# A change to a kernel

A Trainium2 kernel in raw Bass. Each change is traced through the code before it is run; then its result is given, and at the end why.

## The inputs

From the reference program:

~~~python
kernel_name = 'mk_decoder_postln_d1_seqx_r8_18f8ac'
~~~

The reference program's inputs, by name, type and shape:

~~~text
x: float32 [4, 256, 256]
ctx_1024: float32 [4, 256, 128]
L0_attn_wq: float32 [256, 256]
L0_attn_wk: float32 [256, 256]
L0_attn_wv: float32 [256, 256]
L0_attn_wo: float32 [256, 256]
L0_attn_rel_pos: float32 [127, 8]
L0_xattn_in_proj_w: float32 [256, 128]
L0_xattn_conv_w: float32 [256, 1, 4]
L0_xattn_conv_b: float32 [256]
L0_xattn_x_proj_w: float32 [40, 256]
L0_xattn_dt_proj_w: float32 [256, 8]
L0_xattn_dt_proj_b: float32 [256]
L0_xattn_A_log: float32 [256, 16]
L0_xattn_D: float32 [256]
L0_ffn_Wr: float32 [256, 4]
L0_ffn_br: float32 [4]
L0_ffn_Wg: float32 [4, 256, 1024]
L0_ffn_Wu: float32 [4, 256, 1024]
L0_ffn_Wd: float32 [4, 1024, 256]
~~~

## The kernel

This version passes the check below. Parts that the changes do not touch are left out, as marked.

~~~python
from contextlib import ExitStack
import concourse.bass as bass
from concourse import mybir
F32 = mybir.dt.float32
BF16 = mybir.dt.bfloat16
F16 = mybir.dt.float16
I32 = mybir.dt.int32
U32 = mybir.dt.uint32
ALU = mybir.AluOpType
ACT = mybir.ActivationFunctionType
AX = mybir.AxisListType
P = 128
BATCH, SEQ, DM = 4, 256, 256
TOK = BATCH * SEQ
TT = TOK // P
KT = DM // P
HEADS, DH = 32, 8
HALF = 512
DC = 128
STATES, TAPS, RANK = 16, 4, 8
# ... lines 21 to 24 left out
QUADS = HEADS // 4
VW = DH + 1
SPREAD = 2 * SEQ - 1
EXPERTS, DFF = 4, 1024
FT = DFF // P
SLOTS = TT + EXPERTS - 1
EPS = 1e-5
# ... lines 32 to 38 stand in the diff
    with ExitStack() as stack:
        def sb(name, shape, dt=F32):
            return stack.enter_context(nc.sbuf_tensor(name, shape, dt))
        def sem(name):
            return stack.enter_context(nc.semaphore(name))
        def dram(name, shape, dt):
            return nc.dram_tensor(name, shape, dt, kind="Internal").ap()
# ... lines 46 to 52 stand in the diff
        woT = sb("woT", [P, KT, DM])
        vaug = sb("vaug", [P, TT, HEADS, VW])
# ... lines 55 to 57 left out
        yT = sb("yT", [P, KT, TOK])
        wr_s = sb("wr_s", [P, KT, EXPERTS])
        br_s = sb("br_s", [P, EXPERTS])
        stats = sb("stats", [P, TT, 6])
        mv = sb("mv", [P, TT, 2])
        rstd = sb("rstd", [P, TT])
        nwt = sb("nwt", [P, TT])
        veps = sb("veps", [P, TT])
        ARENA = 41 * 1024
        arena = sb("arena", [P, ARENA])
        top = [0]
        def carve(cols, *shape, dt=F32, rows=P):
            a = arena[0:rows, top[0]:top[0] + cols]
            top[0] += cols
            assert top[0] <= ARENA, top[0]
            if dt != F32:
                a = a.bitcast(dt)
            if len(shape) == 2:
                a = a.rearrange("p (a b) -> p a b", a=shape[0])
            if len(shape) == 3:
                a = a.rearrange("p (a b c) -> p a b c", a=shape[0], b=shape[1])
            return a
        stacks = [carve(HEADS // 2 * SEQ // 2, HEADS // 2, SEQ, dt=BF16) for _ in range(4)]
        qst, kst = stacks[0::2], stacks[1::2]
        stacks_top = top[0]
        prob = [carve(4 * SEQ) for _ in range(4)]
        ctxS = [carve(QUADS * SEQ, QUADS, SEQ) for _ in range(2)]
        ctxn = carve(DM)
        ctxnT = carve(KT * P, KT, P)
        negm = [carve(2 * HEADS, 2, HEADS) for _ in range(2)]
# ... lines 88 to 93 stand in the diff
        wg_s = carve(EXPERTS * KT * DFF)
# ... lines 95 to 101 stand in the diff
        dtu = carve(KT * TOK, KT, TOK)
        bc3 = carve(TOK, 2, TOK, dt=BF16, rows=96)
        sel = carve(STATES * P // 2, STATES, P, dt=BF16, rows=96)
# ... lines 105 to 113 stand in the diff
        ctxT = carve(TOK)
        top[0] = stacks_top
# ... lines 116 to 129 left out
        assert top[0] <= weights_at - 256
        top[0] = weights_at
# ... lines 132 to 138 stand in the diff
        top[0] = weights_at
        spt = carve(KT * TOK, KT, TOK)
        top[0] = dtu_at
        wT = carve(3 * KT * DM, 3 * KT, DM)
        inw = carve(KT * DC, KT, DC)
        inwT = carve(DM)
        assert top[0] <= dtu_at + KT * TOK
# ... lines 146 to 158 stand in the diff
        gate_w = carve(TT)
        oh = carve(TT * EXPERTS, TT, EXPERTS)
# ... lines 161 to 165 left out
        thr = carve(TT)
# ... lines 167 to 170 left out
        ones32 = carve(32)
        pos = carve(TT)
        slot_no = carve(SLOTS)
        e_cmp = carve(SLOTS)
        e_of = carve(SLOTS)
        e_int = carve(SLOTS, dt=I32)
# ... lines 177 to 197 stand in the diff
        ld_w = sem("ld_w")
        ld_misc = sem("ld_misc")
        consts = sem("consts")
# ... lines 201 to 204 left out
        u_ready = sem("u_ready")
        split_ready = sem("split_ready")
# ... lines 207 to 218 stand in the diff
        dve_mark = sem("dve_mark")
# ... lines 220 to 226 stand in the diff
        diag_out = sem("diag_out")
        hank_in = sem("hank_in")
# ... lines 229 to 236 left out
        b_scores = sem("b_scores")
        p_ready = sem("p_ready")
        pv_done = sem("pv_done")
        pv_out = sem("pv_out")
        tail_pe = sem("tail_pe")
        tail_dve = sem("tail_dve")
# ... lines 243 to 265 stand in the diff
        ge_ready = sem("ge_ready")
        h_ready = sem("h_ready")
# ... lines 268 to 295 left out
        def _(sp):
# ... lines 297 to 335 left out
            def send_max(b):
                sp.wait_ge(m_ready, b + 1)
                for hh in range(2):
                    sp.dma_start(qst[b % 2][64 * hh + ROWS:64 * hh + ROWS + 1, :, :],
                                 negmT[16 * hh:16 * hh + 16, :]).then_inc(m_in, 16)
            for b in range(2):
                sp.wait_ge(ones_rows, b + 1)
# ... lines 343 to 345 left out
            sp.wait_ge(scan_in, 1)
            sp.wait_ge(split_ready, BATCH)
            def load_gate_up(dst, src, e):
# ... lines 349 to 372 stand in the diff
            g = nc.gpsimd
            order = [0]
            def link(ins):
                order[0] += 1
                ins.then_inc(pool_order, 1)
                pool.wait_ge(pool_order, order[0])
            link(g.memset(identf[:, :], 0.0))
            g.affine_select(out=identf[:, :], in_=identf[:, :], compare_op=ALU.not_equal, fill=1.0, base=0,
                            pattern=[[-1, P]], channel_multiplier=1).then_inc(consts, 1)
# ... lines 382 to 385 left out
            g.affine_select(out=flip[:, :], in_=flip[:, :], compare_op=ALU.not_equal, fill=1.0, base=-(P - 1),
                            pattern=[[1, P]], channel_multiplier=1)
            link(g.memset(sel, 0.0))
            for k in range(3):
                link(g.affine_select(out=sel, in_=sel, compare_op=ALU.not_equal, fill=1.0, base=-32 * k,
                                     pattern=[[-1, STATES], [0, P]], channel_multiplier=1))
            g.memset(vaug[:, :, :, DH:VW], 1.0)
            link(g.memset(rows_s[:, :, :], 0.0))
            for buf in range(2):
                if buf:
                    pool.wait_ge(pe_fill, F_Q)
                for lo in (32, 96):
                    ins = g.memset(kst[buf][lo:lo + 32, :, :], 1.0)
                    link(ins)
# ... lines 400 to 405 stand in the diff
                    wait_evac(pool, F_C + b // 2)
                link(g.tensor_copy(bc3[:, :, cols], bcf[:, :, cols]))
                link(g.tensor_tensor(bcf[:, :, cols], bcf[:, :, cols], bc3[:, :, cols], ALU.subtract))
                link(g.tensor_copy(bc3[32:64, :, cols], bcf[32:64, :, cols]))
                link(g.tensor_copy(bc3[64:96, :, cols], bcf[64:96, :, cols]))
                link(g.tensor_tensor(bc3[64:96, :, cols], bcf[64:96, :, cols], bc3[64:96, :, cols], ALU.subtract))
# ... lines 412 to 447 stand in the diff
            def begin(j):
                if j >= 8:
                    wait_evac(pe, j - 8)
                return j % 8
            pe.wait_ge(consts, 1)
# ... lines 453 to 523 left out
            project_u(F_C, xpC, 96)
            wait_evac(pe, FILLS - 1)
# ... lines 526 to 532 stand in the diff
                    last = mm(ps[:, 4 + m % 2, i * SEQ:(i + 1) * SEQ], sel[:, n, :],
                              bc3[:, i, b * SEQ:(b + 1) * SEQ], start=True, stop=True)
                last.then_inc(bc_ready, 1)
            pe.wait_ge(hank_ready, 1)
            def scores_a(b, pair, qt, n):
                bank = n % 2
                hh, h0 = pair // 8, 2 * pair % 16
# ... lines 540 to 548 left out
            def scores_b(b, qd, kt, pr):
# ... lines 550 to 552 left out
                hh, h0 = qd // 4, 4 * qd % 16
# ... lines 554 to 577 left out
            def misc_begin():
                if misc[0]:
                    pe.wait_ge(tail_dve, misc[0])
                misc[0] += 1
            def turn_max(b):
                pe.wait_ge(a_max, 32 * (b + 1))
                misc_begin()
                for qt in range(KT):
                    last = nc.tensor.transpose(ps[0:HEADS, 7, qt * P:(qt + 1) * P], negm[b % 2][:, qt, :],
                                               identf[:, :])
                last.then_inc(tail_pe, 1)
            def tail(b, step):
                qt, k = step // 4, step % 4
                if k < 2:
                    pe.wait_ge(pv_out, QUADS * (b + 1) + 1)
                misc_begin()
                if k < 2:
                    for i in range(4):
                        last = nc.tensor.transpose(ps[:, 7, i * P:(i + 1) * P],
                                                   ctxS[b % 2][:, 4 * k + i, qt * P:(qt + 1) * P], identf[:, :])
                elif k == 2:
                    for i in range(KT):
                        last = nc.tensor.transpose(ps[:, 7, i * P:(i + 1) * P], ctxn[:, i * P:(i + 1) * P],
                                                   identf[:, :])
                else:
                    for i in range(KT):
# ... lines 604 to 609 stand in the diff
                    scores_a(*unit)
            turn_max(0)
            spread(0)
            for b in range(BATCH):
                pe.wait_ge(m_in, 32 * (b + 1))
                for qd in range(QUADS):
                    if qd in (0, 4) and b + 1 < BATCH:
                        pe.wait_ge(stack_in[(b + 1) % 2][qd // 4], 16 * 12 * ((b + 1) // 2 + 1))
                    for i in range(4):
# ... lines 619 to 622 left out
                            scores_a(*unit)
# ... lines 624 to 658 stand in the diff
            mm(ps[:, 5, 0:EXPERTS * TT], ltri, oh_cols, start=True, stop=True)
            mm(ps[:, 6, 0:EXPERTS * TT], ones_b, oh_cols, start=True, stop=True).then_inc(count_pe, 1)
# ... lines 661 to 680 stand in the diff
                            last = mm(ps[:, b0 + fh, :], xcur[:, k, :],
                                      w[:, bass.ds((e * KT + k) * DFF + fh * HALF, HALF)], start=(k == 0), stop=(k == KT - 1))
                last.then_inc(gu_done, 1)
            def turn_h(s):
                pe.wait_ge(h_ready, s + 1)
                for f in range(FT):
                    last = nc.tensor.transpose(ps[:, 4 + f // 4, (f % 4) * P:(f % 4 + 1) * P],
                                               hcur[:, f * P:(f + 1) * P], identf[:, :])
                last.then_inc(ht_pe, 1)
            def down(s, e):
                pe.wait_ge(ht_ready, s + 1)
                pe.wait_ge(z_ready, s + 1)
                for f in range(FT):
                    last = mm(ps[:, 6, 0:DM], hT[:, f, :], wd_s[:, bass.ds((e * FT + f) * DM, DM)], start=(f == 0),
                              stop=(f == FT - 1))
# ... lines 696 to 707 stand in the diff
            A = nc.scalar.activation
# ... lines 709 to 711 left out
            for j in range(2):
                bank = filled(F_CTX + j)
                A(ctxT[:, j * HALF:(j + 1) * HALF], ps[:, bank, :], ACT.Copy).then_inc(act_evac, 1)
            bank = filled(F_DTW)
            A(dtwT, ps[0:RANK, bank, 0:DM], ACT.Copy).then_inc(act_evac, 1)
            act.wait_ge(consts, 2)
# ... lines 718 to 756 left out
            for j in range(4):
                bank = filled(F_V + j)
                A(vaug[:, 2 * j:2 * j + 2, :, 0:DH].rearrange("p t h d -> p (t h) d"),
                  ps[:, bank, :].rearrange("p (h d) -> p h d", d=DH), ACT.Copy).then_inc(act_evac, 1)
            for i, f in enumerate((F_B, F_C)):
                for hf in range(2):
                    bank = filled(f + hf)
                    A(bcf[:, i, hf * HALF:(hf + 1) * HALF], ps[0:96, bank, :], ACT.Copy).then_inc(act_evac, 1)
            def decay(m):
                b, n = m // STATES, m % STATES
                act.wait_ge(scanned, m + 1 if m >= 4 else 4)
                for k in range(KT):
                    A(dA[m % 4][:, k, 1:SEQ], dts[:, k, b * SEQ + 1:(b + 1) * SEQ], ACT.Exp,
                      scale=acol[:, k, n:n + 1]).then_inc(da_ready, 1)
# ... lines 771 to 776 stand in the diff
                if slot >= 2:
                    act.wait_ge(pv_done, slot - 1)
                A(prob[2 * (slot % 2) + kt][:, pr * HALF:(pr + 1) * HALF], ps[:, 2 + n % 2, :],
# ... lines 780 to 817 stand in the diff
            put_hT(SLOTS - 1)
        @block.vector
        def _(dve):
            v = nc.vector
            order = [0]
            def link(ins):
                order[0] += 1
                ins.then_inc(dve_order, 1)
                dve.wait_ge(dve_order, order[0])
            R = RANK + 2 * STATES
            dve.wait_ge(consts, 2)
# ... lines 829 to 888 left out
            dve.sem_inc(pv_out, 1)
            dve.sem_inc(scan_in, 1)
            def inject(m):
                b = m // STATES
                dve.wait_ge(bc_ready, m + 1)
                v.tensor_tensor(dBu[m % 2], dtu[:, :, b * SEQ:(b + 1) * SEQ],
                                ps[:, 4 + m % 2, 0:SEQ].rearrange("p (o l) -> p o l", o=1)
                                .broadcast_to([P, KT, SEQ]), ALU.mult).then_inc(dbu_ready, 1)
            def scan(m):
# ... lines 898 to 922 stand in the diff
                dve.wait_ge(tail_pe, misc[0])
            def put_max(b):
                misc_filled()
                if b:
                    dve.wait_ge(m_in, 32 * b)
                link(v.tensor_scalar_mul(negmT, ps[0:HEADS, 7, 0:SEQ], -1.0))
                dve.sem_inc(m_ready, 1)
                dve.sem_inc(tail_dve, 1)
            def tail(b, step):
                qt, k = step // 4, step % 4
                misc_filled()
                if k < 2:
                    quad = ps[:, 7, :].rearrange("p (h c) -> p h c", c=32)
                    link(v.reciprocal(rcp.rearrange("p (h o) -> p h o", o=1), quad[:, :, DH:VW]))
                    v.tensor_tensor(ctxn[:, k * P:(k + 1) * P].rearrange("p (h d) -> p h d", d=DH),
                                    quad[:, :, 0:DH],
                                    rcp.rearrange("p (h o) -> p h o", o=1).broadcast_to([P, 16, DH]),
                                    ALU.mult).then_inc(tail_dve, 1)
                elif k == 2:
                    v.tensor_copy(ctxnT.rearrange("p k t -> p (k t)"), ps[:, 7, 0:DM]).then_inc(tail_dve, 1)
                else:
                    t = 2 * b + qt
                    v.tensor_tensor(xres[:, t, :], xres[:, t, :], ps[:, 7, 0:DM], ALU.add).then_inc(tail_dve, 1)
# ... lines 946 to 951 stand in the diff
            put_max(0)
            for b in range(BATCH):
                for qd in range(QUADS):
                    for i in range(4):
# ... lines 956 to 958 left out
                        for unit in quarter(a_units(b + 1, qd), i):
# ... lines 960 to 1021 stand in the diff
            link(v.tensor_tensor(lg, lg, lmax3, ALU.subtract))
# ... lines 1023 to 1026 left out
                link(v.tensor_tensor(run, run, oh[:, :, e], ALU.max))
            dve.sem_inc(oh_ready, 1)
# ... lines 1029 to 1036 stand in the diff
            link(v.tensor_copy(total.rearrange("p e t -> p (e t)"), ps[:, 6, 0:EXPERTS * TT]))
            for e in range(EXPERTS):
# ... lines 1039 to 1053 left out
            for t in range(TT):
                v.tensor_scalar(onehot[t], iota16, pos[:, t:t + 1], None, ALU.is_equal).then_inc(hot_ready, 1)
            link(v.tensor_scalar(e_of, slot_no, tile0[:, 1:2], None, ALU.is_ge))
            for e in range(2, EXPERTS):
                link(v.scalar_tensor_tensor(out=e_of, in0=slot_no, scalar=tile0[:, e:e + 1], in1=e_of,
# ... lines 1059 to 1072 stand in the diff
                    ins.then_inc(row_order, 1)
# ... lines 1074 to 1080 stand in the diff
                step(v.bn_aggr(mv[:, 0, :], stats[:, 0, :]))
                dve.sem_inc(z_ready, 1)
# ... lines 1083 to 1089 left out
                v.tensor_scalar(row, zrow, mv[:, 0, 0:1], rs, ALU.subtract, ALU.mult).then_inc(row_ready, 1)
            dve.sem_inc(row_ready, 1)
# ... lines 1092 to 1117 left out
~~~

## The check

Each version is built for the chip and then run in the instruction-level simulator with its race detector on. The run must end, and the outputs must be finite and agree with the reference within bounds. A version can fail by a data race, a semaphore race, a deadlock, NaN or inf, wrong values, a read of memory that it has not written, or a refusal by the build. The simulator fills memory that was never written with NaN and refuses most reads of bytes that still belong to an earlier tile.

## Change 1, to the kernel above

~~~diff
--- before.py
+++ after.py
@@ -32,7 +32,6 @@
 LOG1P = [1.0, -0.499998927, 0.333297104, -0.249516159, 0.196632743, -0.152696669, 0.105436236, -0.0563736148,
          0.0195425283, -0.00317605701]
 RSQRT_SEED = 0x5F3759DF
-XW = DM + 4
 FAR = 2048
 def decoder_layer(nc, x, ctx_in, wq, wk, wv, wo, rel_pos, in_proj_w, conv_w, conv_b, x_proj_w, dt_proj_w,
                   dt_proj_b, A_log, D, Wr, br, Wg, Wu, Wd, out):
@@ -46,7 +45,7 @@
         diag_d = dram("diag_d", (1, SPREAD), F32)
         qp_d = [dram(f"qp{i}_d", (DM, TOK), BF16) for i in range(3)]
         kp_d = [dram(f"kp{i}_d", (DM, TOK), BF16) for i in range(3)]
-        x2_d = dram("x2_d", (TOK, XW), F32)
+        x2_d = dram("x2_d", (TOK, DM), F32)
         xres = sb("xres", [P, TT, DM])
         identf = sb("identf", [P, P])
         flip = sb("flip", [P, P], F16)
@@ -88,6 +87,7 @@
         negmT = carve(SEQ // 2, dt=BF16, rows=HEADS)
         rcp = carve(16)
         acol = carve(KT * STATES, KT, STATES)
+        lg = carve(TT * EXPERTS, TT, EXPERTS)
         weights_at = stacks_top + 4096 + 4096 + 1024
         assert top[0] <= weights_at
         top[0] = weights_at
@@ -95,7 +95,7 @@
         wu_s = carve(EXPERTS * KT * DFF)
         wd_s = carve(EXPERTS * FT * DM)
         weights_end = top[0]
-        late_at = weights_at + EXPERTS * KT * DFF + 2 * KT * DFF
+        late_at = weights_at + (EXPERTS + 1) * KT * DFF
         top[0] = late_at
         dts = carve(KT * TOK, KT, TOK)
         dtu_at = top[0]
@@ -105,9 +105,14 @@
         tiles_at = top[0]
         dA = [carve(HALF, KT, SEQ) for _ in range(4)]
         dBu = [carve(HALF, KT, SEQ) for _ in range(2)]
-        hst = [carve(HALF, KT, SEQ) for _ in range(2)]
-        prod = [carve(HALF, KT, SEQ) for _ in range(4)]
-        assert top[0] <= weights_end
+        hst = [carve(HALF, KT, SEQ) for _ in range(4)]
+        crow = [carve(SEQ) for _ in range(2)]
+        gate_at = weights_end - 3 * KT * SEQ
+        assert top[0] <= gate_at and gate_at >= weights_end - FT * DM
+        top[0] = gate_at
+        sg = carve(KT * SEQ, KT, SEQ)
+        gated = carve(KT * SEQ, KT, SEQ)
+        x2T = carve(KT * SEQ, KT, SEQ)
         top[0] = stacks_top // 2
         w_raw = carve(4 * KT * DM, 4 * KT, DM)
         ctx_tok = carve(TT * DC, TT, DC)
@@ -132,7 +137,6 @@
         xin = carve(KT * BATCH * PB, KT, BATCH, PB)
         u = carve(KT * TOK, KT, TOK)
         ta = carve(KT * TOK, KT, TOK)
-        tb = carve(KT * TOK, KT, TOK)
         bcf = carve(2 * TOK, 2, TOK, rows=96)
         dtlow = carve(TOK, rows=RANK)
         assert top[0] <= late_at
@@ -146,13 +150,9 @@
         top[0] = tiles_at
         rest = [carve(KT * TOK, KT, TOK) for _ in range(2)]
         xT = carve(KT * TOK, KT, TOK)
+        tb = carve(KT * TOK, KT, TOK)
         assert top[0] <= weights_end
         top[0] = 0
-        sg = carve(TT * DM, TT, DM)
-        gated = carve(TT * DM, TT, DM)
-        x2T = carve(KT * TOK, KT, TOK)
-        x2 = carve(TT * XW, TT, XW)
-        lg = carve(TT * EXPERTS, TT, EXPERTS)
         ex = carve(TT * EXPERTS, TT, EXPERTS)
         lmax = carve(TT)
         lsum = carve(TT)
@@ -177,21 +177,20 @@
         idx = carve(SLOTS, dt=U32)
         ltri = carve(P // 2, dt=BF16)
         ones_b = carve(P // 2, dt=BF16)
-        tokid = carve(TT, dt=F16)[:, 0:TT]
+        tokg = carve(2 * TT * 2, TT, 4, dt=F16)
+        gslot = carve(SLOTS)
         iota16 = carve(SLOTS * P // 2, dt=F16)
-        assert top[0] <= weights_at, (top[0], weights_at)
-        top[0] = 0
+        assert top[0] <= stacks_top // 2
+        top[0] = stacks_top // 2
         onehot = [carve(SLOTS * P // 2, dt=F16) for _ in range(TT)]
-        assert top[0] <= 3 * TT * DM
-        rows_s = sb("rows_s", [P, SLOTS, XW])
-        top[0] = 0
-        xsT = carve(KT * SLOTS * P, KT, SLOTS * P)
+        xrow = carve(DM)
         xcur = carve(KT * P, KT, P)
         ge = carve(DFF)
         hcur = carve(DFF)
         hT = carve(FT * P, FT, P)
         zrow = carve(DM)
         assert top[0] <= weights_at
+        rows_s = sb("rows_s", [P, SLOTS, DM])
         ps = stack.enter_context(nc.psum_tensor("ps", [P, 8, HALF], F32))
         ld_ctx = sem("ld_ctx")
         ld_x = sem("ld_x")
@@ -207,12 +206,13 @@
         dbu_ready = sem("dbu_ready")
         row_order = sem("row_order")
         sp_exp = sem("sp_exp")
+        c_ready = sem("c_ready")
+        hc_ready = sem("hc_ready")
         a_exp = sem("a_exp")
         scan_in = sem("scan_in")
         bc_ready = sem("bc_ready")
         da_ready = sem("da_ready")
         scanned = sem("scanned")
-        prod_ready = sem("prod_ready")
         y_added = sem("y_added")
         pe_mark = sem("pe_mark")
         act_mark = sem("act_mark")
@@ -220,7 +220,6 @@
         dve_order = sem("dve_order")
         act_order = sem("act_order")
         pool_order = sem("pool_order")
-        mixer_done = sem("mixer_done")
         part_ready = [[sem(f"part_ready{n}{i}") for i in range(3)] for n in range(2)]
         part_out = [sem(f"part_out{i}") for i in range(3)]
         diag_ready = sem("diag_ready")
@@ -243,23 +242,19 @@
         x1_ready = sem("x1_ready")
         sg_ready = sem("sg_ready")
         gated_ready = sem("gated_ready")
-        back_pe = sem("back_pe")
         x2_ready = sem("x2_ready")
-        x2t_pe = sem("x2t_pe")
-        x2t_out = sem("x2t_out")
-        logit_pe = sem("logit_pe")
         logit_dve = sem("logit_dve")
         gate_exp = sem("gate_exp")
         oh_ready = sem("oh_ready")
         count_pe = sem("count_pe")
         hot_ready = sem("hot_ready")
         idx_pe = sem("idx_pe")
-        x2_full = sem("x2_full")
         x2_out = sem("x2_out")
         idx_ready = sem("idx_ready")
         rows_in = [sem(f"rows_in{s}") for s in range(SLOTS)]
-        xs_pe = sem("xs_pe")
-        xs_out = sem("xs_out")
+        xrow_ready = sem("xrow_ready")
+        xt_pe = sem("xt_pe")
+        last_wd = sem("last_wd")
         w_in = sem("w_in")
         xcur_ready = sem("xcur_ready")
         gu_done = sem("gu_done")
@@ -349,24 +344,33 @@
                 for k in range(KT):
                     sp.dma_start(dst[:, (e * KT + k) * DFF:(e * KT + k + 1) * DFF],
                                  src[e, k * P:(k + 1) * P, :]).then_inc(w_in, 16)
-            early = [(wg_s, Wg, e) for e in range(EXPERTS)] + [(wu_s, Wu, e) for e in range(2)]
+            early = [(wg_s, Wg, e) for e in range(EXPERTS)] + [(wu_s, Wu, 0)]
+            def load_down(e):
+                sp.dma_start(wd_s[:, e * FT * DM:(e + 1) * FT * DM].rearrange("p (k f) -> p k f", k=FT),
+                             Wd[e].rearrange("(k p) f -> p k f", p=P)).then_inc(w_in, 16)
+            def store_x2(b):
+                sp.wait_ge(x2_ready, b + 1)
+                sp.dma_start(x2_d.rearrange("(t p) c -> p t c", p=P)[:, 2 * b:2 * b + 2, :],
+                             xres[:, 2 * b:2 * b + 2, :]).then_inc(x2_out, 16)
             for b in range(BATCH):
                 for hh in range(2):
+                    if hh == 1 and b + 1 < BATCH:
+                        send_max(b + 1)
                     if b + 2 < BATCH:
                         sp.wait_ge(b_scores, 4 * (QUADS * b + 4 * (hh + 1)))
                         load_stack(b + 2, hh)
                     if early:
                         load_gate_up(*early.pop(0))
-                if b + 1 < BATCH:
-                    send_max(b + 1)
+                if b:
+                    store_x2(b - 1)
             sp.wait_ge(y_added, STATES * BATCH)
-            for e in range(2, EXPERTS):
+            for e in range(1, EXPERTS):
                 load_gate_up(wu_s, Wu, e)
-            for e in range(EXPERTS):
-                sp.dma_start(wd_s[:, e * FT * DM:(e + 1) * FT * DM].rearrange("p (k f) -> p k f", k=FT),
-                             Wd[e].rearrange("(k p) f -> p k f", p=P)).then_inc(w_in, 16)
-            sp.wait_ge(x2_full, 1)
-            sp.dma_start(x2_d.rearrange("(t p) c -> p t c", p=P), x2).then_inc(x2_out, 16)
+            for e in range(EXPERTS - 1):
+                load_down(e)
+            store_x2(BATCH - 1)
+            sp.wait_ge(oh_ready, 1)
+            load_down(EXPERTS - 1)
             sp.wait_ge(out_done, 16 * SLOTS)
         @block.gpsimd
         def _(pool):
@@ -400,6 +404,21 @@
                 pool.sem_inc(ones_rows, 1)
                 if buf == 0:
                     pool.sem_inc(consts, 1)
+            def routing_constants():
+                pool.wait_ge(b_scores, 4 * 3 * QUADS)
+                link(g.iota(thr, pattern=[[P, TT]], base=0, channel_multiplier=0,
+                            allow_small_or_imprecise_dtypes=True))
+                link(g.iota(slot_no, pattern=[[1, SLOTS]], base=0, channel_multiplier=0,
+                            allow_small_or_imprecise_dtypes=True))
+                link(g.iota(iota16, pattern=[[1, SLOTS * P]], base=0, channel_multiplier=0,
+                            allow_small_or_imprecise_dtypes=True))
+                link(g.iota(tokg[:, :, 0], pattern=[[P, TT]], base=-FAR, channel_multiplier=1,
+                            allow_small_or_imprecise_dtypes=True))
+                link(g.memset(ones32, 1.0))
+                link(g.memset(ones_b, 1.0))
+                link(g.memset(ltri, 1.0))
+                g.affine_select(out=ltri, in_=ltri, compare_op=ALU.is_gt, fill=0.0, base=0,
+                                pattern=[[1, P]], channel_multiplier=-1).then_inc(consts, 1)
             for b in range(BATCH):
                 cols = slice(b * SEQ, (b + 1) * SEQ)
                 if b % 2 == 0:
@@ -412,36 +431,49 @@
                 pool.sem_inc(split_ready, 1)
             for m in range(STATES * BATCH):
                 b = m // STATES
-                pool.wait_ge(prod_ready, m + 1)
+                if m == 3 * STATES + 8:
+                    routing_constants()
+                h = hst[m % 4]
+                pool.wait_ge(scanned, m + 5)
+                pool.wait_ge(c_ready, m + 1)
+                g.tensor_tensor(h, h, crow[m % 2].rearrange("p (o l) -> p o l", o=1).broadcast_to([P, KT, SEQ]),
+                                ALU.mult).then_inc(hc_ready, 1)
+                pool.wait_ge(hc_ready, m + 1)
                 y = yT[:, :, b * SEQ:(b + 1) * SEQ]
                 if m:
                     pool.wait_ge(y_added, m)
-                g.tensor_tensor(y, y, prod[m % 4], ALU.add).then_inc(y_added, 1)
-            pool.wait_ge(x1_ready, 1)
-            g.iota(thr, pattern=[[P, TT]], base=0, channel_multiplier=0, allow_small_or_imprecise_dtypes=True)
-            g.iota(slot_no, pattern=[[1, SLOTS]], base=0, channel_multiplier=0,
-                   allow_small_or_imprecise_dtypes=True)
-            g.iota(iota16, pattern=[[1, SLOTS * P]], base=0, channel_multiplier=0,
-                   allow_small_or_imprecise_dtypes=True)
-            g.iota(tokid, pattern=[[P, TT]], base=-FAR, channel_multiplier=1,
-                   allow_small_or_imprecise_dtypes=True)
-            g.memset(ones32, 1.0)
-            g.memset(ones_b, 1.0)
-            link(g.memset(ltri, 1.0))
-            g.affine_select(out=ltri, in_=ltri, compare_op=ALU.is_gt, fill=0.0, base=0,
-                            pattern=[[1, P]], channel_multiplier=-1).then_inc(consts, 1)
-            pool.wait_ge(x2_out, 16)
-            pool.wait_ge(idx_ready, 1)
-            for s in range(SLOTS):
+                g.tensor_tensor(y, y, h, ALU.add).then_inc(y_added, 1)
+            def gather(s):
                 g.indirect_dma_start(out=rows_s[:, s, :], out_offset=None, in_=x2_d,
                                      in_offset=bass.IndirectOffsetOnAxis(ap=idx[:, s:s + 1], axis=0),
                                      bounds_check=TOK - 1, oob_is_err=False).then_inc(rows_in[s], 16)
-            for s in range(SLOTS):
+            def hand_row(s):
+                pool.wait_ge(rows_in[s], 16)
+                if s:
+                    pool.wait_ge(xt_pe, s)
+                g.tensor_copy(xrow, rows_s[:, s, :]).then_inc(xrow_ready, 1)
+            def scatter(s):
                 pool.wait_ge(row_ready, s + 2)
                 g.indirect_dma_start(out=out.rearrange("b s d -> (b s) d"),
                                      out_offset=bass.IndirectOffsetOnAxis(ap=idx[:, s:s + 1], axis=0),
-                                     in_=rows_s[:, s, 0:DM], in_offset=None,
+                                     in_=rows_s[:, s, :], in_offset=None,
                                      bounds_check=TOK - 1, oob_is_err=False).then_inc(out_done, 16)
+            pool.wait_ge(x2_out, 16 * BATCH)
+            pool.wait_ge(idx_ready, 1)
+            for s in range(3):
+                gather(s)
+            hand_row(0)
+            for s in range(3, 7):
+                gather(s)
+            hand_row(1)
+            for s in range(7, SLOTS):
+                gather(s)
+            for s in range(2, SLOTS):
+                hand_row(s)
+                if s >= 3:
+                    scatter(s - 3)
+            for s in range(SLOTS - 3, SLOTS):
+                scatter(s)
         @block.tensor
         def _(pe):
             mm = nc.tensor.matmul
@@ -526,7 +558,7 @@
             def spread(m):
                 b, n = m // STATES, m % STATES
                 if m >= 2:
-                    pe.wait_ge(prod_ready, m - 1)
+                    pe.wait_ge(c_ready, m - 1)
                 if n == 0:
                     pe.wait_ge(split_ready, b + 1)
                 for i in range(2):
@@ -604,6 +636,29 @@
                         last = mm(ps[:, 7, 0:DM], ctxnT[:, i, :], woT[:, i, :], start=(i == 0),
                                   stop=(i == KT - 1))
                 last.then_inc(tail_pe, 1)
+            def turn_back(b):
+                pe.wait_ge(gated_ready, b + 1)
+                misc_begin()
+                for i in range(4):
+                    lt, k = i // 2, i % 2
+                    last = nc.tensor.transpose(ps[:, 7, i * P:(i + 1) * P], gated[:, k, lt * P:(lt + 1) * P],
+                                               identf[:, :])
+                last.then_inc(tail_pe, 1)
+            def turn_x2(b):
+                pe.wait_ge(x2_ready, b + 1)
+                misc_begin()
+                for i in range(4):
+                    k, lt = i // 2, i % 2
+                    last = nc.tensor.transpose(ps[:, 7, i * P:(i + 1) * P], xres[:, 2 * b + lt, k * P:(k + 1) * P],
+                                               identf[:, :])
+                last.then_inc(tail_pe, 1)
+            def route(b):
+                misc_begin()
+                for lt in range(2):
+                    for k in range(KT):
+                        last = mm(ps[:, 7, lt * EXPERTS:(lt + 1) * EXPERTS], x2T[:, k, lt * P:(lt + 1) * P],
+                                  wr_s[:, k, :], start=(k == 0), stop=(k == KT - 1))
+                last.then_inc(tail_pe, 1)
             for hh in range(2):
                 pe.wait_ge(stack_in[0][hh], 16 * 12)
                 for unit in [u_ for qd in range(QUADS) for u_ in a_units(0, qd) if u_[1] // 8 == hh]:
@@ -624,35 +679,22 @@
                         scores_b(b, qd, i // 2, i % 2)
                         if i == 1 and (b or qd):
                             weigh(b - (qd == 0), (qd - 1) % QUADS)
-                    if qd == 7 and b + 1 < BATCH:
-                        turn_max(b + 1)
-                    if b and qd >= 1:
-                        for step in ([qd - 1] if qd < 7 else [6, 7]):
-                            tail(b - 1, step)
+                        if b and 1 <= qd <= 4 and i % 2 == 1:
+                            tail(b - 1, 2 * (qd - 1) + i // 2)
+                        if b and (qd, i) == (5, 3):
+                            turn_back(b - 1)
+                        if b and (qd, i) == (6, 3):
+                            turn_x2(b - 1)
+                        if b + 1 < BATCH and (qd, i) == (7, 1):
+                            turn_max(b + 1)
+                        if b and (qd, i) == (7, 3):
+                            route(b - 1)
             weigh(BATCH - 1, QUADS - 1)
             for step in range(8):
                 tail(BATCH - 1, step)
-            pe.wait_ge(gated_ready, 1)
-            for j in range(4):
-                for i in range(4):
-                    t, k = 2 * j + i // 2, i % 2
-                    b, lt = t // 2, t % 2
-                    last = nc.tensor.transpose(ps[:, j, i * P:(i + 1) * P],
-                                               gated[:, k * BATCH + b, lt * P:(lt + 1) * P], identf[:, :])
-                last.then_inc(back_pe, 1)
-            pe.wait_ge(x2_ready, 1)
-            for j in range(4):
-                for i in range(4):
-                    t = 4 * (j % 2) + i
-                    last = nc.tensor.transpose(ps[:, j, i * P:(i + 1) * P],
-                                               x2[:, t, (j // 2) * P:(j // 2 + 1) * P], identf[:, :])
-                last.then_inc(x2t_pe, 1)
-            pe.wait_ge(x2t_out, 4)
-            for t in range(TT):
-                for k in range(KT):
-                    last = mm(ps[:, 4, t * EXPERTS:(t + 1) * EXPERTS], x2T[:, k, t * P:(t + 1) * P], wr_s[:, k, :],
-                              start=(k == 0), stop=(k == KT - 1))
-            last.then_inc(logit_pe, 1)
+            turn_back(BATCH - 1)
+            turn_x2(BATCH - 1)
+            route(BATCH - 1)
             pe.wait_ge(oh_ready, 1)
             pe.wait_ge(consts, 4)
             oh_cols = ohb.rearrange("p e t -> p (e t)")
@@ -661,20 +703,18 @@
             pe.wait_ge(hot_ready, TT)
             for s in range(SLOTS):
                 for t in range(TT):
-                    last = mm(ps[:, 7, s:s + 1], onehot[t][:, s * P:(s + 1) * P], tokid[:, t:t + 1],
+                    last = mm(ps[:, 7, 4 * s:4 * s + 3], onehot[t][:, s * P:(s + 1) * P], tokg[:, t, 0:3],
                               start=(t == 0), stop=(t == TT - 1))
             last.then_inc(idx_pe, 1)
-            for j in range(2 * ((SLOTS + 3) // 4)):
-                k, s0 = j % 2, 4 * (j // 2)
-                for i in range(min(4, SLOTS - s0)):
-                    pe.wait_ge(rows_in[s0 + i], 16)
-                    last = nc.tensor.transpose(ps[:, j, i * P:(i + 1) * P],
-                                               rows_s[:, s0 + i, k * P:(k + 1) * P], identf[:, :])
-                last.then_inc(xs_pe, 1)
-            pe.wait_ge(xs_out, 6)
-            pe.wait_ge(w_in, 16 * 20)
+            def turn_x(s):
+                pe.wait_ge(xrow_ready, s + 1)
+                pe.wait_ge(xcur_ready, s + 1)
+                for k in range(KT):
+                    last = nc.tensor.transpose(ps[:, 7, k * P:(k + 1) * P], xrow[:, k * P:(k + 1) * P],
+                                               identf[:, :])
+                last.then_inc(xt_pe, 1)
             def gate_up(s, e):
-                pe.wait_ge(xcur_ready, s + 1)
+                pe.wait_ge(xcur_ready, s + 2)
                 for w, b0 in ((wg_s, 0), (wu_s, 2)):
                     for fh in range(2):
                         for k in range(KT):
@@ -696,12 +736,20 @@
                 last.then_inc(y_done, 1)
             def expert_of(s):
                 return pe.value_load(e_int[0:1, bass.ds(s, 1)], min_val=0, max_val=EXPERTS - 1)
+            pe.wait_ge(idx_ready, 1)
+            turn_x(0)
+            pe.wait_ge(w_in, 16 * 20)
             gate_up(0, expert_of(0))
+            turn_x(1)
             turn_h(0)
-            with pe.Fori(1, SLOTS) as s:
+            with pe.Fori(1, SLOTS - 1) as s:
                 gate_up(s, expert_of(s))
+                turn_x(s + 1)
                 down(s - 1, expert_of(s - 1))
                 turn_h(s)
+            gate_up(SLOTS - 1, expert_of(SLOTS - 1))
+            down(SLOTS - 2, expert_of(SLOTS - 2))
+            turn_h(SLOTS - 1)
             down(SLOTS - 1, expert_of(SLOTS - 1))
         @block.scalar
         def _(act):
@@ -771,6 +819,19 @@
             act.wait_ge(scan_in, 1)
             decay(0)
             decay(1)
+            def take_c(m):
+                act.wait_ge(dbu_ready, m + 1)
+                if m >= 2:
+                    act.wait_ge(hc_ready, m - 1)
+                A(crow[m % 2], ps[:, 4 + m % 2, SEQ:2 * SEQ], ACT.Copy).then_inc(c_ready, 1)
+            def copy_context(n):
+                act.wait_ge(pv_done, n + 1)
+                if n >= 2 * QUADS and n % QUADS == 0:
+                    act.wait_ge(x1_ready, n // QUADS - 1)
+                A(ctxS[n // QUADS % 2][:, n % QUADS, :], ps[:, 6, 0:SEQ], ACT.Copy).then_inc(pv_out, 1)
+            def squash(b):
+                act.wait_ge(x1_ready, b + 1)
+                A(sg, xres[:, 2 * b:2 * b + 2, :], ACT.Tanh, scale=0.5).then_inc(sg_ready, 1)
             for n in range(4 * QUADS * BATCH):
                 slot, kt, pr = n // 4, n // 2 % 2, n % 2
                 act.wait_ge(b_scores, n + 1)
@@ -780,38 +841,35 @@
                   ACT.Exp).then_inc(p_ready, 1)
                 if n % 2 == 0 and n // 2 + 2 < STATES * BATCH:
                     decay(n // 2 + 2)
-            act.wait_ge(x1_ready, 1)
-            A(sg, xres[:, :, :], ACT.Silu).then_inc(sg_ready, 1)
-            for j in range(4):
-                act.wait_ge(x2t_pe, j + 1)
-                A(x2T[:, j // 2, (j % 2) * HALF:(j % 2 + 1) * HALF], ps[:, j, :], ACT.Copy).then_inc(x2t_out, 1)
+                if n % 2 == 1:
+                    take_c(n // 2)
+                if n % 4 == 1 and slot:
+                    copy_context(slot - 1)
+                if slot // QUADS and slot % QUADS == 5 and n % 4 == 0:
+                    squash(slot // QUADS - 1)
+            copy_context(QUADS * BATCH - 1)
+            squash(BATCH - 1)
             act.wait_ge(logit_dve, 1)
             A(ex, lg, ACT.Exp).then_inc(gate_exp, 1)
-            for j in range(2 * ((SLOTS + 3) // 4)):
-                k, s0 = j % 2, 4 * (j // 2)
-                w = min(4, SLOTS - s0) * P
-                act.wait_ge(xs_pe, j + 1)
-                A(xsT[:, k, s0 * P:s0 * P + w], ps[:, j, 0:w], ACT.Copy).then_inc(xs_out, 1)
-            act.wait_ge(xs_out, 6)
             def take_x(s):
-                A(xcur, xsT[:, :, bass.ds(s * P, P)], ACT.Copy).then_inc(xcur_ready, 1)
+                act.wait_ge(xt_pe, s + 1)
+                act.wait_ge(gu_done, s + 1)
+                A(xcur.rearrange("p k t -> p (k t)"), ps[:, 7, 0:DM], ACT.Copy).then_inc(xcur_ready, 1)
             def silu_gate(s):
-                act.wait_ge(gu_done, s + 1)
+                act.wait_ge(gu_done, s + 2)
                 A(ge, ps[:, 0:2, :].rearrange("p b c -> p (b c)"), ACT.Silu).then_inc(ge_ready, 1)
             def put_hT(s):
                 act.wait_ge(ht_pe, s + 1)
                 A(hT.rearrange("p f t -> p (f t)"), ps[:, 4:6, :].rearrange("p b c -> p (b c)"),
                   ACT.Copy).then_inc(ht_ready, 1)
+            act.sem_inc(xcur_ready, 1)
+            act.sem_inc(gu_done, 1)
             take_x(0)
             silu_gate(0)
-            act.wait_ge(gu_done, 1)
-            act.sem_inc(act_mark, 1)
             take_x(1)
             put_hT(0)
             with act.Fori(1, SLOTS - 1) as s:
                 silu_gate(s)
-                act.wait_ge(gu_done, s + 1)
-                act.sem_inc(act_mark, 1)
                 take_x(s + 1)
                 put_hT(s)
             silu_gate(SLOTS - 1)
@@ -898,25 +956,16 @@
                 flat = "p k l -> p (k l)"
                 dve.wait_ge(dbu_ready, m + 1)
                 dve.wait_ge(da_ready, 2 * m + 2)
-                v.tensor_tensor_scan(out=hst[m % 2].rearrange(flat), data0=dA[m % 4].rearrange(flat),
+                if m >= 4:
+                    dve.wait_ge(y_added, m - 3)
+                v.tensor_tensor_scan(out=hst[m % 4].rearrange(flat), data0=dA[m % 4].rearrange(flat),
                                      data1=dBu[m % 2].rearrange(flat), initial=0.0, op0=ALU.mult,
                                      op1=ALU.add).then_inc(scanned, 1)
-            def read_out(m):
-                dve.wait_ge(scanned, m + 5)
-                if m >= 4:
-                    dve.wait_ge(y_added, m - 3)
-                v.tensor_tensor(prod[m % 4], hst[m % 2],
-                                ps[:, 4 + m % 2, SEQ:2 * SEQ].rearrange("p (o l) -> p o l", o=1)
-                                .broadcast_to([P, KT, SEQ]), ALU.mult).then_inc(prod_ready, 1)
             def maxima(b, pair, qt, n):
                 dve.wait_ge(a_scores, n + 1)
                 v.tensor_reduce(negm[b % 2][:, qt, 2 * pair:2 * pair + 2],
                                 ps[:, n % 2, :].rearrange("p (h k) -> p h k", h=2), axis=AX.X,
                                 op=ALU.max).then_inc(a_max, 1)
-            def copy_context(b, qd):
-                n = QUADS * b + qd
-                dve.wait_ge(pv_done, n + 1)
-                v.tensor_copy(ctxS[b % 2][:, qd, :], ps[:, 6, 0:SEQ]).then_inc(pv_out, 1)
             misc = [0]
             def misc_filled():
                 misc[0] += 1
@@ -946,6 +995,51 @@
                     dve.wait_ge(tail_dve, misc[0])
                     link(v.bn_stats(stats[:, t, :], xres[:, t, :]))
                     link(v.bn_aggr(mv[:, t, :], stats[:, t, :]))
+            def normalise(b):
+                two = slice(2 * b, 2 * b + 2)
+                vb, rb, wb = veps[:, two], rstd[:, two], nwt[:, two]
+                link(v.tensor_scalar_add(vb, mv[:, two, 1], EPS))
+                link(v.tensor_scalar(rb.bitcast(I32), vb.bitcast(I32), 1, None, ALU.logical_shift_right))
+                link(v.tensor_scalar(rb.bitcast(I32), rb.bitcast(I32), -1.0, float(RSQRT_SEED), ALU.mult, ALU.add))
+                link(v.tensor_scalar_mul(vb, vb, -0.5))
+                for _ in range(3):
+                    link(v.tensor_tensor(wb, rb, rb, ALU.mult))
+                    link(v.tensor_tensor(wb, wb, vb, ALU.mult))
+                    link(v.scalar_tensor_tensor(out=rb, in0=wb, scalar=1.5, in1=rb, op0=ALU.add, op1=ALU.mult))
+                for t in (2 * b, 2 * b + 1):
+                    ins = v.tensor_scalar(xres[:, t, :], xres[:, t, :], mv[:, t, 0:1], rstd[:, t:t + 1],
+                                          ALU.subtract, ALU.mult)
+                link(ins)
+            def finish_x1(b):
+                normalise(b)
+                dve.sem_inc(x1_ready, 1)
+            def gate(b):
+                dve.wait_ge(sg_ready, b + 1)
+                dve.wait_ge(y_added, STATES * (b + 1))
+                link(v.scalar_tensor_tensor(out=sg, in0=sg, scalar=1.0, in1=xres[:, 2 * b:2 * b + 2, :], op0=ALU.add,
+                                            op1=ALU.mult))
+                v.scalar_tensor_tensor(out=gated, in0=sg, scalar=0.5, in1=yT[:, :, b * SEQ:(b + 1) * SEQ],
+                                       op0=ALU.mult, op1=ALU.mult).then_inc(gated_ready, 1)
+            def finish_x2(b):
+                misc_filled()
+                both = xres[:, 2 * b:2 * b + 2, :].rearrange("p t d -> p (t d)")
+                link(v.tensor_tensor(both, both, ps[:, 7, :], ALU.add))
+                dve.sem_inc(tail_dve, 1)
+                for t in (2 * b, 2 * b + 1):
+                    link(v.bn_stats(stats[:, t, :], xres[:, t, :]))
+                for t in (2 * b, 2 * b + 1):
+                    link(v.bn_aggr(mv[:, t, :], stats[:, t, :]))
+                normalise(b)
+                dve.sem_inc(x2_ready, 1)
+            def put_x2(b):
+                misc_filled()
+                v.tensor_copy(x2T.rearrange("p k t -> p (k t)"), ps[:, 7, :]).then_inc(tail_dve, 1)
+            def put_logits(b):
+                misc_filled()
+                v.tensor_tensor(lg[:, 2 * b:2 * b + 2, :],
+                                ps[:, 7, 0:2 * EXPERTS].rearrange("p (t e) -> p t e", e=EXPERTS),
+                                br_s[:, :].rearrange("p (o e) -> p o e", o=1).broadcast_to([P, 2, EXPERTS]),
+                                ALU.add).then_inc(tail_dve, 1)
             for qd in range(QUADS):
                 for unit in a_units(0, qd):
                     maxima(*unit)
@@ -960,62 +1054,28 @@
                             maxima(*unit)
                         if i % 2 == 0:
                             scan(m)
-                        else:
-                            read_out(m)
-                        if i == 1 and (b or qd):
-                            copy_context(b - (qd == 0), (qd - 1) % QUADS)
-                    if qd == 7 and b + 1 < BATCH:
-                        put_max(b + 1)
-                    if b and qd >= 1:
-                        for step in ([qd - 1] if qd < 7 else [6, 7]):
-                            tail(b - 1, step)
-            copy_context(BATCH - 1, QUADS - 1)
+                        if b and 1 <= qd <= 4 and i % 2 == 1:
+                            tail(b - 1, 2 * (qd - 1) + i // 2)
+                        if b and (qd, i) == (4, 3):
+                            finish_x1(b - 1)
+                        if b and (qd, i) == (5, 1):
+                            gate(b - 1)
+                        if b and (qd, i) == (6, 0):
+                            finish_x2(b - 1)
+                        if b and (qd, i) == (7, 0):
+                            put_x2(b - 1)
+                        if b + 1 < BATCH and (qd, i) == (7, 1):
+                            put_max(b + 1)
+                        if b and (qd, i) == (7, 3):
+                            put_logits(b - 1)
             for step in range(8):
                 tail(BATCH - 1, step)
-            def inverse_root():
-                link(v.tensor_scalar_add(veps[:, :], mv[:, :, 1], EPS))
-                link(v.tensor_scalar(rstd[:, :].bitcast(I32), veps[:, :].bitcast(I32), 1, None,
-                                     ALU.logical_shift_right))
-                link(v.tensor_scalar(rstd[:, :].bitcast(I32), rstd[:, :].bitcast(I32), -1.0, float(RSQRT_SEED),
-                                     ALU.mult, ALU.add))
-                link(v.tensor_scalar_mul(veps[:, :], veps[:, :], -0.5))
-                for _ in range(3):
-                    link(v.tensor_tensor(nwt[:, :], rstd[:, :], rstd[:, :], ALU.mult))
-                    link(v.tensor_tensor(nwt[:, :], nwt[:, :], veps[:, :], ALU.mult))
-                    link(v.scalar_tensor_tensor(out=rstd[:, :], in0=nwt[:, :], scalar=1.5, in1=rstd[:, :],
-                                                op0=ALU.add, op1=ALU.mult))
-            def normalise(dst):
-                inverse_root()
-                for t in range(TT):
-                    link(v.tensor_scalar(dst(t), xres[:, t, :], mv[:, t, 0:1], rstd[:, t:t + 1], ALU.subtract,
-                                         ALU.mult))
-            normalise(lambda t: xres[:, t, :])
-            dve.sem_inc(x1_ready, 1)
-            dve.wait_ge(sg_ready, 1)
-            dve.wait_ge(y_added, STATES * BATCH)
-            for k in range(KT):
-                ins = v.tensor_tensor(gated[:, k * BATCH:(k + 1) * BATCH, :],
-                                      sg.rearrange("p (b k) l -> p k b l", k=KT)[:, k],
-                                      yT[:, k, :].rearrange("p (b l) -> p b l", b=BATCH), ALU.mult)
-                link(ins)
-            dve.sem_inc(gated_ready, 1)
-            for j in range(4):
-                dve.wait_ge(back_pe, j + 1)
-                link(v.tensor_tensor(xres[:, 2 * j:2 * j + 2, :].rearrange("p t d -> p (t d)"),
-                                     xres[:, 2 * j:2 * j + 2, :].rearrange("p t d -> p (t d)"), ps[:, j, :],
-                                     ALU.add))
-                for t in (2 * j, 2 * j + 1):
-                    v.bn_stats(stats[:, t, :], xres[:, t, :])
-                link(v.memset(nwt[:, 0:1], 0.0))
-                for t in (2 * j, 2 * j + 1):
-                    link(v.bn_aggr(mv[:, t, :], stats[:, t, :]))
-            link(v.memset(x2, 0.0))
-            normalise(lambda t: x2[:, t, 0:DM])
-            dve.sem_inc(x2_ready, 1)
-            dve.wait_ge(logit_pe, 1)
-            link(v.tensor_tensor(lg, ps[:, 4, 0:TT * EXPERTS].rearrange("p (t e) -> p t e", e=EXPERTS),
-                                 br_s[:, :].rearrange("p (o e) -> p o e", o=1).broadcast_to([P, TT, EXPERTS]),
-                                 ALU.add))
+            finish_x1(BATCH - 1)
+            gate(BATCH - 1)
+            finish_x2(BATCH - 1)
+            put_x2(BATCH - 1)
+            put_logits(BATCH - 1)
+            dve.wait_ge(tail_dve, misc[0])
             link(v.tensor_reduce(lmax, lg, axis=AX.X, op=ALU.max))
             lmax3 = lmax.rearrange("p (t o) -> p t o", o=1).broadcast_to([P, TT, EXPERTS])
             link(v.tensor_tensor(oh, lg, lmax3, ALU.is_ge))
@@ -1029,8 +1089,8 @@
             dve.wait_ge(gate_exp, 1)
             link(v.tensor_reduce(lsum, ex, axis=AX.X, op=ALU.add))
             link(v.reciprocal(gate_w, lsum))
-            link(v.tensor_copy(x2[:, :, DM:DM + 1], gate_w.rearrange("p (t o) -> p t o", o=1)))
-            dve.sem_inc(x2_full, 1)
+            link(v.tensor_copy(tokg[:, :, 1], gate_w))
+            link(v.tensor_tensor(tokg[:, :, 2], gate_w, tokg[:, :, 1], ALU.subtract))
             dve.wait_ge(count_pe, 1)
             dve.wait_ge(consts, 4)
             v.tensor_copy(within.rearrange("p e t -> p (e t)"), ps[:, 5, 0:EXPERTS * TT])
@@ -1059,14 +1119,16 @@
                                             op0=ALU.is_ge, op1=ALU.add))
             link(v.tensor_copy(e_int, e_of))
             dve.wait_ge(idx_pe, 1)
-            link(v.tensor_scalar_add(idx, ps[:, 7, 0:SLOTS], float(FAR)))
+            found = ps[:, 7, 0:4 * SLOTS].rearrange("p (s c) -> p s c", c=4)
+            link(v.tensor_scalar_add(idx, found[:, :, 0], float(FAR)))
+            link(v.tensor_copy(gslot, found[:, :, 1]))
+            link(v.tensor_tensor(gslot, gslot, found[:, :, 2], ALU.add))
             dve.sem_inc(idx_ready, 1)
             def make_h(s):
                 dve.wait_ge(ge_ready, s + 1)
                 v.tensor_tensor(hcur, ge, ps[:, 2:4, :].rearrange("p b c -> p (b c)"), ALU.mult).then_inc(h_ready, 1)
             def finish_rows(s):
-                row = rows_s[:, bass.ds(s, 1), 0:DM].rearrange("p o d -> p (o d)")
-                gate = rows_s[:, bass.ds(s, 1), DM:DM + 1].rearrange("p o d -> p (o d)")
+                row = rows_s[:, bass.ds(s, 1), :].rearrange("p o d -> p (o d)")
                 at = [ROW_STEPS * s]
                 def step(ins):
                     at[0] = at[0] + 1
@@ -1074,7 +1136,7 @@
                     dve.wait_ge(row_order, at[0])
                 dve.wait_ge(row_ready, s + 1)
                 dve.wait_ge(y_done, s + 1)
-                step(v.scalar_tensor_tensor(out=zrow, in0=ps[:, 6, 0:DM], scalar=gate, in1=row, op0=ALU.mult,
+                step(v.scalar_tensor_tensor(out=zrow, in0=ps[:, 6, 0:DM], scalar=gslot[:, bass.ds(s, 1)], in1=row, op0=ALU.mult,
                                             op1=ALU.add))
                 step(v.bn_stats(stats[:, 0, :], zrow))
                 dve.sem_inc(dve_mark, 1)
~~~

### Trace

1. Hunks in order.
 - XW is dropped and `x2_d` becomes 256 columns wide.
 - `lg` moves beside `acol`, and `late_at` drops by 2048.
 - `hst` grows to 4 slots, `prod` goes, and `crow` and a gate region (`sg`, `gated`, `x2T`) come in. `tb` moves behind `xT`.
 - The routing arena is re-laid with `tokg`, `gslot`, `xrow` and a narrower `rows_s`.
 - Semaphores `c_ready`, `hc_ready`, `xrow_ready`, `xt_pe` are new.
 - SP reorders `send_max`, the weight loads and `store_x2`.
 - Pool takes the C multiply, early constants, and interleaved gather, `hand_row` and scatter.
 - PE gains `turn_back`, `turn_x2`, `route` and `turn_x`. ACT gains `take_c`, `copy_context` and `squash`. DVE loses `read_out` and runs both norms per batch.

2. Arena sums in fp32 columns. `stacks_top` = 8192 and `weights_at` = 17408. After the stacks: 4096+4096+256+256+128+128+16+32+32 = 9040, under 9216. `late_at` is +10240, and xin, u, ta, bcf, dtlow need about 9240. `tiles_at` = +16384, and dA 2048, dBu 1024, hst 2048, crow 512 end at +22016. `gate_at` = +23040, which is at least +22528. `tb` ends exactly at +24576, and `weights_end` = 41984 = 41*1024. Every printed assert holds.

3. Do weight loads hit live data? Early loads are four Wg and Wu 0, up to +10240, which is `late_at`. Wu 1..3 cover dts to sel, and Wd 0..2 cover the tiles, all behind `y_added` 64. That last add follows the last scan, `hc_ready` and `c_ready`. Wd 3 covers the gate region and waits for `oh_ready`, which DVE raises after `route(3)` was consumed. `w_in`: 16 gate/up loads plus 4 down loads give 20.

4. Routing region 0..4096 is buffer 0 of the stacks. Pool writes it after `b_scores` 96, when batches 0 to 2 are scored; batch 3 uses buffer 1. `onehot` runs 4096..9728 over buffer 1 and `prob`. DVE writes it after batch 3's tails and route. `hT` reaches 13312, inside old `ctxS`, well below `lg` at 17200.

5. C path, m=0: `take_c(0)` waits `dbu_ready` 1, so DVE has left bank 4 before ACT reads it. `spread(2)` waits `c_ready` 1, so both readers are gone. m=2: `crow[0]` waits `hc_ready` 1. Pool's multiply waits `scanned` m+5 (four preset) and `c_ready` m+1; the add waits `hc_ready` m+1. `scan(4)` waits `y_added` 1 before reusing `hst[0]`. At m=63 the same offsets hold.

6. Removing `read_out` removed DVE's `scanned` wait. Does `inject(m+2)` overwrite `dBu[m%2]` while `scan(m)` reads it? Both run on DVE, whose queue is strict FIFO; the Trainium skill's VectorE page warns about same-engine read-after-write. Here the later instruction writes what the earlier one reads, and new values are read only after `dbu_ready`. This looks harmless: `scan(m+1)` first waits for `dbu_ready` m+2, which `inject(m+1)` raises, and that instruction comes after `scan(m)` on DVE.

7. Context path. `copy_context(n)` waits `pv_done` n+1; `pv_out` keeps its one preset from DVE, ahead of `scan_in`, which ACT awaits. Reuse of `ctxS[0]` at n=16 waits `x1_ready` 1, after batch 0's tails. At n=24 it waits 2.

8. Bank 7 turns for b≥1 on PE: eight tails, `turn_back` (5,3), `turn_x2` (6,3), `turn_max` (7,1), `route` (7,3). DVE: eight tails, `finish_x2` (6,0), `put_x2` (7,0), `put_max` (7,1), `put_logits` (7,3). The same sequence, each adding one `tail_dve`. `squash` at quad 5 waits for `finish_x1` at (4,3), and `gate` at (5,1) waits for it. PE waits for `gated_ready` only at (5,3). No cycle there.

9. `turn_max(b+1)` waits `a_max` at 32*(b+2), but now stands after i=1 of quad 7. Are all batch b+1 score units issued by then? If `quarter(a_units(b+1, 7), i)` leaves any unit for i=2 or 3, PE waits for a maximum whose scores it has not issued, and DVE sits in `put_max`. The definitions of `a_units` and `quarter` are left out. The printed lines show 32 units per batch and half-stack waits at quads 0 and 4, but not how quad 7 is filled. PE, DVE and SP were moved consistently. This stays an open risk, not an established cycle.

10. Values. `squash` gives tanh(x/2); `(sg+1)*x*0.5*y` is silu(x)*y. `turn_back` places gated[k, lt] at column 2*lt+k, matching xres tile lt, half k. `turn_x2` places (k, lt) at 2*k+lt, matching `x2T`. `normalise` links only its last instruction per pair; the former bn_stats pair leaned on the same in-order completion, and FIFO supports it.

11. `tokg` has 64 fp16 columns, so its rearrange gives [P,8,8]; the indices 0..2 used are legal. Token ids -2048..-1025 are exact in fp16, and gate is high plus low part. The 11 slot groups run one after another, columns 4s..4s+2; column 3 is never read. An empty slot yields id 2048, skipped by the bounds check, on rows zeroed earlier. PE reads `tokg` after `consts` 4 and `hot_ready` 8.

12. Expert pipeline. ACT presets `xcur_ready` and `gu_done` to 1. `turn_x(0)` needs `xcur_ready` 1 and follows `idx_ready`, so bank 7's index read is over. `gate_up(0)` needs 2, from `take_x(0)`. `take_x(1)` needs `gu_done` 2 and `xt_pe` 2. Middle s=5: `turn_x(6)` waits `xcur_ready` 7, so `take_x(5)` has read bank 7. Last: s=9 turns row 10, then `gate_up(10)` waits 12. No wait can be met by a foreign increment, since PE's first `gu_done` follows ACT's presets.

13. Pool: `hand_row(s)` waits `xt_pe` s before overwriting `xrow`. `scatter(s-3)` waits `row_ready` s-1, produced well before PE needs row s+1. `finish_rows(s)` overwrites `rows_s` only after `y_done`, which descends from the copy. Stores of `x2_d` total 64 and are awaited before the first gather.

14. Weighing: no certain fault appears in the printed lines. The main risk is the early `turn_max`, which would hang if units remain in the last two quarters. The riskiest new access is the in-place multiply on `hst`, closed by `dve.wait_ge(y_added, m - 3)`. The forecast is a pass, with deadlock as the chief alternative.

Verdict before the run: it passes the check (chance of passing: 66 in 100).

### Result

The version passed the check.

## Why change 1 passed

A near version failed with a data race:

~~~text
RaceCondition: Single-core race (core 0)
WRITE(arena) without proper synchronization with prior op READ(arena) which is Pool instruction #44, but this WRITE is only synchronized with Pool instructions through #27.
Prior Instruction I-330 :  PL TensorTensor wait:S[hc_ready]>=1 out=[dt.float32@yT_set:[[2048, 128], [1024, 2], [1, 256]]] in=[dt.float32@yT_set:[[2048, 128], [1024, 2], [1, 256]], dt.float32@arena_set+36864:[[41984, 128], [1, 512]]] op=AluOpType.add  update:S[y_added]++1
[cut]
~~~

From that version to this one:

~~~diff
--- before.py
+++ after.py
@@ -959,5 +959,5 @@
                 if m >= 4:
                     dve.wait_ge(y_added, m - 3)
-                v.tensor_tensor_scan(out=hst[m % 2].rearrange(flat), data0=dA[m % 4].rearrange(flat),
+                v.tensor_tensor_scan(out=hst[m % 4].rearrange(flat), data0=dA[m % 4].rearrange(flat),
                                      data1=dBu[m % 2].rearrange(flat), initial=0.0, op0=ALU.mult,
                                      op1=ALU.add).then_inc(scanned, 1)
~~~

The easiest place to break is the state buffer that DVE writes and Pool now multiplies in place, then adds into `yT`. Pool takes `h = hst[m % 4]`. DVE's only guard on reuse is `if m >= 4: dve.wait_ge(y_added, m - 3)`, which covers the add of m-4, so it is right only if the scan rotates over four slots. `out=hst[m % 4].rearrange(flat)` does that: `scan(4)` waits for `y_added` 1 before it overwrites slot 0.

The near version differs only in `hst[m % 2]`. Its message names Pool's add waiting `hc_ready>=1`, which reads arena offset 36864. The carves put `hst[0]` there: 33792 for `tiles_at`, plus 2048 for `dA` and 1024 for `dBu`. The write is cut from the message; it is likely `scan(2)`, which reaches slot 0 with no `y_added` wait because m < 4. The rule that decides comes from the code and the message: a write needs a wait covering the other engine's last read. Beyond the race, Pool would have read `hst[2]`, which that scan never fills (not run).

The trace in hindsight. The forecast was right. Step 5 decided it: it paired `scan(4)` with `y_added` 1 on `hst[0]`, and step 14 named that wait for the in-place multiply. Step 5 did not say that the first four scans need no wait only because they have four separate slots, which is where the near version broke.



Step 9 rested on the left-out `a_units` and `quarter`; the pass settles that the early `turn_max` does not hang. Step 2's "about 9240" rested on the left-out PB; the build's assert held. Step 6's overwrite of `dBu` raised no report in the simulator: the wait for `dbu_ready` m+2 in `scan(m+1)`, met by `inject(m+1)`, covers `scan(m)` before `inject(m+2)` is issued.

To carry over. When a consumer moves to another engine and works in place on a rotating buffer, check that producer and consumer use the same modulus and that the reuse wait's offset equals that number of slots, including the first trips where the wait is skipped.
